# A change to a kernel

A Trainium2 kernel in raw Bass. Each change is traced through the code before it is run; then its result is given, and at the end why.

## The inputs

From the reference program:

~~~python
kernel_name = 'mk_xattn_seq_d1_seqx_r8_5d478d'
_drawn_inputs = setup_inputs
def setup_inputs(seed: int=0):
    np.random.seed(seed)
    _w = jnp.asarray
    def _rec_inputs():
        import jax
        import jax.numpy as jnp
        _rk = jax.random.key(seed)
        x = -0.0002928 + 1 * jax.random.normal(jax.random.fold_in(_rk, 1), (1, 1024, 128), jnp.float32)
        _lenS = 1024 - jax.random.randint(jax.random.fold_in(_rk, 7), (1,), 0, max(1, 1024 // 4) + 1, jnp.int32)
        _lenS2 = 6404 - jax.random.randint(jax.random.fold_in(_rk, 8), (1,), 0, max(1, 6404 // 4) + 1, jnp.int32)
        _ctx_1024P = jax.random.normal(jax.random.fold_in(_rk, 11), (1, 16, 128), jnp.float32)
        _ctx_1024c = jax.random.dirichlet(jax.random.fold_in(_rk, 511), 0.3 * jnp.ones((16,), jnp.float32), (1, 6404))
        _ctx_1024t = jnp.einsum('bsk,bkd->bsd', _ctx_1024c, _ctx_1024P)
        _ctx_1024t = _ctx_1024t * jax.lax.rsqrt(jnp.mean(jnp.square(_ctx_1024t)) + 1e-12) * 0.953939
        ctx_1024 = -1.39393e-06 + 0.999914 * (_ctx_1024t + 0.3 * jax.random.normal(jax.random.fold_in(_rk, 611), (1, 6404, 128), jnp.float32))
        return (x, ctx_1024)
    x, ctx_1024 = _rec_inputs()
    def _L0_xattn_setup():
        import jax, jax.numpy as jnp
        import numpy as np
        N_HEADS, D_MODEL, D_K, D_V = (16, 128, 64, 64)
        B, S = (2, 256)
        key = jax.random.key(seed)
        k = jax.random.split(key, 7)
        s = 1.0 / np.sqrt(D_MODEL)
        return {'input_Q': jax.random.normal(k[0], (B, S, D_MODEL), jnp.float32), 'input_K': jax.random.normal(k[1], (B, S, D_MODEL), jnp.float32), 'input_V': jax.random.normal(k[2], (B, S, D_MODEL), jnp.float32), 'W_Q': jax.random.normal(k[3], (D_MODEL, N_HEADS * D_K), jnp.float32) * s, 'W_K': jax.random.normal(k[4], (D_MODEL, N_HEADS * D_K), jnp.float32) * s, 'W_V': jax.random.normal(k[5], (D_MODEL, N_HEADS * D_V), jnp.float32) * s, 'W_O': jax.random.normal(k[6], (N_HEADS * D_V, D_MODEL), jnp.float32) * s}
    _L0_xattn_all = _L0_xattn_setup()
    _L0_xattn_in = {k: v for k, v in _L0_xattn_all.items() if k in ('W_Q', 'W_K', 'W_V', 'W_O')}
    del _L0_xattn_all
    return {'x': x, 'ctx_1024': ctx_1024, 'L0_xattn_W_Q': _L0_xattn_in['W_Q'], 'L0_xattn_W_K': _L0_xattn_in['W_K'], 'L0_xattn_W_V': _L0_xattn_in['W_V'], 'L0_xattn_W_O': _L0_xattn_in['W_O']}
def setup_inputs(seed=0):
    import zlib
    import numpy as np
    out = dict(_drawn_inputs(seed))
    spreads = {}
    factors = {}
    for name, (base, spread) in spreads.items():
        noise = np.random.default_rng([zlib.crc32(name.encode()), seed]).standard_normal(out[name].shape)
        drawn = base * np.exp(spread * noise) if base else spread * noise
        out[name] = jnp.asarray(drawn.astype(out[name].dtype))
    for name, factor in factors.items():
        out[name] = (out[name] * factor).astype(out[name].dtype)
    return out
~~~

## The kernel

This version passes the check below. Parts that the changes do not touch are left out, as marked.

~~~python
import concourse.bass as bass
from concourse import mybir
from contextlib import ExitStack
F32 = mybir.dt.float32
I32 = mybir.dt.int32
ALU = mybir.AluOpType
ACT = mybir.ActivationFunctionType
AX = mybir.AxisListType
def cross_attention_kernel(nc: bass.Bass, xT: bass.AP, x: bass.AP, ctxT: bass.AP, w_q: bass.AP,
                           w_k: bass.AP, w_v: bass.AP, w_o: bass.AP, out: bass.AP):
    D, NQ = xT.shape
    NK = ctxT.shape[1]
    HD = w_q.shape[1]
    DH = 64
    PAIRS = HD // (2 * DH)
    SCALE = float(DH) ** -0.5
    P = 128
    QH = 512
    NQH = NQ // QH
    QT = NQ // P
    PASSES = PAIRS * NQH
    CHUNKS = -(-NK // P)
    LAST_KEYS = NK - (CHUNKS - 1) * P
    FULL_CHUNKS = NK // P
    UNITS = PASSES * FULL_CHUNKS + 1
    LEFT = LAST_KEYS
    LEFT_AT = FULL_CHUNKS * P
    LEFT_ROWS = 2 * PAIRS * LEFT
    LEFT_STEP, LEFT_EXP_STEP = 40, 27
    LEFT_WORK = {15: "kl", 17: "vl", 19: "wt", 21: "gl", 23: "sl", 25: "vw"}
    Y_LEFT_STEP = 30
    LEFT_KINDS = ("kl", "vl", "wt", "gl", "sl", "vw", "yl")
    GROUPS = ((0, 1), (2, 3), (4, 5), (6,), (7,))
    EARLY_GROUPS = 2
    BLOCK = 4
    BK = BLOCK * P
    FULL_BLOCKS = NK // BK
    TAIL_KEYS = NK - FULL_BLOCKS * BK
    TAIL_CHUNKS = CHUNKS - FULL_BLOCKS * BLOCK
    TAIL_COLS = TAIL_CHUNKS * P
    BLOCKS = FULL_BLOCKS + 1
    KEY_COLS = CHUNKS * P
    TAIL_AT = FULL_BLOCKS * BK
    AHEAD = 2
    RING = 4
    EPS = 1e-5
    WARM_UP = 4
    SUM_MOST, SUM_LEAST = 1e20, 1e-20
    SQ = 32
    QUADS = P // SQ
    SQUARES = 2 * QH // SQ
    TURN_STEP, FOLD_STEP, INV_STEP = 2, 4, 9
    assert NQH == 2 and BLOCKS == 13 and TAIL_CHUNKS == 3 and QT == 8
    assert CHUNKS == FULL_CHUNKS + 1 and LEFT_ROWS == DH
    def chunks_of(t):
        return CHUNKS if t == PASSES - 1 else FULL_CHUNKS
    def place(u):
        t = min(u // FULL_CHUNKS, PASSES - 1)
        return t, u - t * FULL_CHUNKS
    def work_at(t, c):
        pair, h = t // 2, t % 2
        if t == 0 and c in LEFT_WORK:
            return (LEFT_WORK[c], 0, 0)
        if t == PASSES - 1 and c == Y_LEFT_STEP:
            return ("yl", 0, 0)
        if h == 0:
            if t == 0 and c in (0, 1, 7):
                return {0: ("k", 0, 1), 1: ("v", 0, 1), 7: ("q", 0, 1)}[c]
            at = c - 2 if t == 0 else c
            if at >= 0 and at % 4 == 0 and at // 4 + 2 < BLOCKS:
                return ("k", pair, at // 4 + 2)
            if at >= 2 and at % 4 == 2 and at // 4 + 2 < BLOCKS:
                return ("v", pair, at // 4 + 2)
        elif pair + 1 < PAIRS and c in (0, 36, 38, 40, 42, 44):
            n = (0, 36, 38, 40, 42, 44).index(c)
            return (("q", "q", "k", "v", "k", "v")[n], pair + 1, (0, 1, 0, 0, 1, 1)[n])
        return None
    FIRST = [("a", 0, 0), ("q", 0, 0), ("k", 0, 0), ("v", 0, 0)]
    WHOLE = FIRST[:2]
    COUNT = {}
    for found in FIRST + [work_at(t, c) for t in range(PASSES) for c in range(CHUNKS)] + [("d", PASSES - 1, 0)]:
        if found is not None:
            COUNT[found] = len(COUNT) + 1
    ctx = ExitStack()
    with ctx:
        def sb(name, shape, dt=F32):
            return ctx.enter_context(nc.sbuf_tensor(name, shape, dt))
        def pb(name, shape):
            return ctx.enter_context(nc.psum_tensor(name, shape, F32))
        def sem(name):
            return ctx.enter_context(nc.semaphore(name))
# ... lines 92 to 95 left out
        wk_sb = sb("wk_sb", [P, HD])
        wv_sb = sb("wv_sb", [P, HD])
        ctx_all = sb("ctx_all", [P, KEY_COLS])
        k_all = sb("k_all", [P, KEY_COLS])
        v_all = sb("v_all", [P, CHUNKS, 2 * DH])
# ... lines 101 to 111 left out
        inv_dram = nc.dram_tensor("inv_dram", [PASSES, 2 * QH], F32, kind="Internal").ap()
# ... lines 113 to 131 left out
        use_general = sb("use_general", [1, 1], I32)
        wq_turned = y
        g_row = k_all[:, 0:KEY_COLS]
        g_w = sb("g_w", [P, 3, 2 * DH])
        g_q = sb("g_q", [P, P])
        g_k = sb("g_k", [P, BK])
        g_v = sb("g_v", [P, 2 * DH])
        g_p = sb("g_p", [P, P])
        g_pT = sb("g_pT", [P, P])
        g_acc = sb("g_acc", [P, P])
        g_max = sb("g_max", [P, 1])
        g_bias = sb("g_bias", [P, 1])
        g_sum = sb("g_sum", [P, 1])
# ... lines 145 to 147 left out
        o_ps = pb("o_ps", [P, 2, QH])
        w_ps = pb("w_ps", [P, 2, QH])
# ... lines 150 to 154 left out
        chunk_loaded = sem("chunk_loaded")
        ctx_loaded = [sem(f"ctx_loaded{i}") for i in range(BLOCKS)]
        first_w_loaded = {kind: sem(f"first_w{kind}_loaded") for kind in "kqv"}
        rest_w_loaded = sem("rest_w_loaded")
        zeros_ready = sem("zeros_ready")
        consts_ready = sem("consts_ready")
        work_done = sem("work_done")
        first_copied = sem("first_copied")
        work_ready = sem("work_ready")
# ... lines 164 to 178 left out
        inv_written = sem("inv_written")
        inv_loaded = sem("inv_loaded")
        limits_done = sem("limits_done")
        left_zeroed = sem("left_zeroed")
        v_left_ready = sem("v_left_ready")
        left_ready = sem("left_ready")
        left_loaded = sem("left_loaded")
# ... lines 186 to 199 left out
        identity_ready = sem("identity_ready")
# ... lines 201 to 219 left out
        def part(n):
            return slice(n * DH, (n + 1) * DH)
# ... lines 222 to 225 left out
        def spread(buf, head):
            return buf.rearrange("p (n h k) -> p n h k", h=2, k=LEFT)[:, :, head, :]
        def spread_wide(head):
            return v_wide[part(head), :].rearrange("p (n m) -> p n m", n=PAIRS)[:, :, head * LEFT:(head + 1) * LEFT]
        def banks_of(found):
            if found == FIRST[0]:
                return [s_ps[:, 1, 0:QH], s_ps[:, 1, 0:QH]]
            if found in (FIRST[1], FIRST[3]):
                return [o_ps[:, 0, :], o_ps[:, 1, :]]
            return [w_ps[:, 0, :], w_ps[:, 1, :]]
        def first_key(found):
            return P if found == FIRST[2] else 0
        def pieces_of(found):
            one, two = banks_of(found)
            if found == FIRST[0]:
                return one[part(0), 0:P], k_all[part(0), 0:P], two[part(1), 0:P], k_all[part(1), 0:P]
            w = QH // 2
            return one[:, 0:w], q_sb[:, 0, 0:w], two[:, 0:w], q_sb[:, 0, w:QH]
        def target_of(found):
            kind, at, b = found
            if kind == "a":
                return k_all[:, 0:P], P
            if kind == "k":
                skip = first_key(found)
                return k_all[:, b * BK + skip:b * BK + cols_in(b, at)], cols_in(b, at) - skip
            if kind == "v":
                n = cols_in(b, at) // P
                return v_all[:, b * BLOCK:b * BLOCK + n, :].rearrange("p n d -> p (n d)"), cols_in(b, at)
            if kind == "q":
                return q_sb[:, at % 2, b * QH:(b + 1) * QH], QH
            return inv_sum[:, :], QH
        G_CHUNKS_TAIL = TAIL_CHUNKS
        TAIL_SLOT = FULL_BLOCKS
        G_BLOCKS = BLOCKS
        G_TAKES = G_BLOCKS + CHUNKS
# ... lines 261 to 271 left out
        def g_nothing(*_):
            pass
# ... lines 274 to 281 left out
        def _(sp):
# ... lines 283 to 297 left out
            def load_left(t):
                pair, h = t // 2, t % 2
                if t == 0:
                    sp.wait_ge(left_ready, 1)
                else:
                    sp.wait_ge(left_added, t)
                for head in range(2):
                    row = h * DH + (2 * pair + head) * LEFT
                    sp.dma_start(left_rows[:, head * QH:(head + 1) * QH], p_left[row:row + LEFT, :]).then_inc(left_loaded, 16)
            load_left(0)
            sp.wait_ge(left_zeroed, 2)
            for t in range(PASSES - 1):
                sp.wait_ge(quad_sums_ready, t + 1)
                for i in range(QUADS):
                    sp.dma_start(quad_rows[:, i, :], quad_sums[i * SQ:(i + 1) * SQ, :]).then_inc(quad_rows_loaded, 16)
                sp.wait_ge(inv_lines_ready, t + 1)
                sp.dma_start(inv_dram[t, :].rearrange("(j a) -> j a", a=SQ), inv_lines[:, :]).then_inc(inv_written, 16)
                sp.wait_ge(inv_written, 16 * (t + 1))
                if t > 0:
# ... lines 317 to 323 left out
                                 .partition_broadcast(LEFT)).then_inc(inv_left_loaded, 16)
                if t + 1 < PASSES - 1:
                    load_left(t + 1)
            def general():
                def load_weights(pair):
                    sp.wait_ge(g_taken, G_TAKES * 2 * QT * pair + 1)
                    for n, w in enumerate((w_q, w_k, w_v)):
                        sp.dma_start(g_w[:, n, :], w[:, bass.ds(pair * 2 * DH, 2 * DH)]).then_inc(g_w_loaded, 16)
                def load_blocks(pair, t, head, n):
                    for taken, step in ((0, 1), (G_BLOCKS, BLOCK)):
                        with sp.Fori(0, FULL_BLOCKS) as b:
                            sp.wait_ge(g_taken, G_TAKES * n + b * step + taken + 1)
                            sp.dma_start(ctx_all[:, 0:BK], ctxT[:, bass.ds(b * BK, BK)]).then_inc(g_ctx_loaded, 16)
                g_loops(sp, load_weights, g_nothing, load_blocks)
# ... lines 338 to 354 left out
        def _(pool):
# ... lines 356 to 360 left out
                                    base=0, pattern=[[-1, P]], channel_multiplier=1).then_inc(identity_ready, 1)
            nc.gpsimd.memset(v_wide[:, :], 0.0).then_inc(left_zeroed, 1)
            nc.gpsimd.memset(inv_left[:, :], 1.0).then_inc(left_zeroed, 1)
            for t in range(PASSES - 1):
                pair, h = t // 2, t % 2
                pool.wait_ge(o_a_ready, t + 1)
                pool.wait_ge(o_b_ready, t + 1)
                nc.gpsimd.tensor_tensor(out=o_b[:, :], in0=o_a[:, :], in1=o_b[:, :], op=ALU.add).then_inc(o_added, 1)
                pool.wait_ge(o_added, t + 1)
                pool.wait_ge(inv_loaded, 32 * (t + 1))
                nc.gpsimd.tensor_tensor(out=attn[:, pair, h * QH:(h + 1) * QH], in0=o_b[:, :], in1=inv_sum[:, :],
                                        op=ALU.mult).then_inc(norm_done, 1)
            pool.wait_ge(left_loaded, 32 * (PASSES - 1))
            pool.wait_ge(inv_left_loaded, 32 * (PASSES - 1))
            nc.gpsimd.tensor_tensor(out=p_left[:, :], in0=p_left[:, :], in1=inv_left[:, :],
                                    op=ALU.mult).then_inc(left_norm_done, 1)
        @block.tensor
        def _(pe):
            def scores(u):
                t, c = place(u)
                pair, h = t // 2, t % 2
                if u >= 2:
                    pe.wait_ge(probs_ready, u - 1)
                if u == 0:
                    pe.wait_ge(work_ready, COUNT["q", 0, 0])
                    pe.wait_ge(first_copied, COUNT["q", 0, 0])
                if c == 0 and u > 0:
                    pe.wait_ge(work_ready, COUNT["q", pair, h])
                if u == 1:
                    pe.wait_ge(work_ready, COUNT["k", 0, 0])
                if u > 0 and c % BLOCK == 0 and h == 0:
                    pe.wait_ge(work_ready, COUNT["k", pair, c // BLOCK])
                for half in range(2):
                    for head in range(2):
                        last = nc.tensor.matmul(s_ps[part(half), u % 2, head * QH:(head + 1) * QH],
# ... lines 396 to 398 left out
            def product(u):
                t, c = place(u)
                if c == 0 and t > 0:
                    pe.wait_ge(o_a_ready, t)
                    pe.wait_ge(o_b_ready, t)
                if c % BLOCK == 0 and t % 2 == 0:
                    pe.wait_ge(work_ready, COUNT["v", t // 2, c // BLOCK])
                pe.wait_ge(probs_ready, u + 1)
                for rows in range(2):
                    for head in range(2):
                        last = nc.tensor.matmul(o_ps[part(head), rows, :], v_all[part(rows), c, part(head)],
                                                probs[part(rows), u % RING, head * QH:(head + 1) * QH],
                                                start=(c == 0), stop=(c == chunks_of(t) - 1))
                last.then_inc(pv_done, 1)
            def work(found):
# ... lines 414 to 428 left out
                    return
                if found == FIRST[3]:
                    pe.wait_ge(first_copied, COUNT["q", 0, 0])
                    pe.wait_ge(work_ready, COUNT["q", 0, 0])
                if found not in FIRST:
                    pe.wait_ge(work_ready, COUNT[found] - 1)
                if kind in "kqv":
                    if at == 0:
                        pe.wait_ge(first_w_loaded[kind], 16)
# ... lines 438 to 457 left out
                for rows in range(2):
                    for head in range(2):
# ... lines 460 to 468 left out
                        n = target_of(found)[1]
                        last = nc.tensor.matmul(banks[rows][part(head), 0:n], weights, moving, start=True, stop=True)
                last.then_inc(work_done, 1)
            def left_work(found):
                kind = found[0]
                pe.wait_ge(work_ready, COUNT[found] - 1)
                pe.wait_ge(rest_w_loaded, 48)
                if kind in ("kl", "vl"):
                    pe.wait_ge(ctx_loaded[FULL_BLOCKS], 16)
                    w_sb = wk_sb if kind == "kl" else wv_sb
                    for pair in range(PAIRS):
                        for rows in range(2):
                            for head in range(2):
                                at = pair * P + head * DH
                                last = nc.tensor.matmul(w_ps[part(head), rows, pair * LEFT:(pair + 1) * LEFT],
                                                        w_sb[part(rows), at:at + DH], ctx_all[part(rows), LEFT_AT:NK],
                                                        start=True, stop=True)
                elif kind == "wt":
                    pe.wait_ge(identity_ready, 2)
                    for pair in range(PAIRS):
                        for rows in range(2):
                            for head in range(2):
                                at = pair * P + head * DH
                                last = nc.tensor.matmul(w_ps[part(head), rows, pair * DH:(pair + 1) * DH],
                                                        wq_sb[part(rows), at:at + DH], identity[part(rows), part(rows)],
                                                        start=True, stop=True)
                elif kind == "gl":
                    for pair in range(PAIRS):
                        for head in range(2):
                            for half in range(2):
                                last = nc.tensor.matmul(w_ps[part(half), head, pair * LEFT:(pair + 1) * LEFT],
                                                        wq_turned[part(head), pair, part(half)],
                                                        k_left[part(head), pair * LEFT:(pair + 1) * LEFT],
                                                        start=True, stop=True)
                elif kind == "sl":
                    for h in range(NQH):
                        pe.wait_ge(x_loaded[h], 16)
                    for rows in range(2):
                        for h in range(NQH):
                            last = nc.tensor.matmul(w_ps[part(h), rows, :], g_left[part(rows), :],
                                                    xT_sb[part(rows), h * QH:(h + 1) * QH], start=True, stop=True)
                elif kind == "yl":
                    pe.wait_ge(left_norm_done, 1)
                    for j in range(QT // 2):
                        for h in range(NQH):
                            for half in range(2):
                                at = j * P + half * DH
                                last = nc.tensor.matmul(w_ps[part(half), h, j * D:(j + 1) * D],
                                                        p_left[part(h), at:at + DH], vw_left[part(h), :],
                                                        start=True, stop=True)
                else:
                    pe.wait_ge(xres_loaded, 32)
                    for pair in range(PAIRS):
                        for rows in range(2):
                            for h in range(NQH):
                                if 2 * pair + h < PASSES - 1:
                                    last = nc.tensor.matmul(w_ps[part(h), rows, 0:D],
                                                            v_wide[part(rows), pair * LEFT_ROWS:(pair + 1) * LEFT_ROWS],
                                                            wo_sb[part(rows), pair, :], start=(pair == 0),
                                                            stop=(2 * (pair + 1) + h >= PASSES - 1))
                last.then_inc(work_done, 1)
# ... lines 530 to 538 left out
            for u in range(UNITS):
                if u + AHEAD < UNITS:
                    scores(u + AHEAD)
                found = work_at(*place(u))
                if found is not None and found[0] in LEFT_KINDS:
                    left_work(found)
                elif found is not None:
                    work(found)
                product(u)
            work(("d", PASSES - 1, 0))
            def project_output(t, pairs):
                for pair in pairs:
                    last = nc.tensor.matmul(y_ps[t], attn[:, pair, t * P:(t + 1) * P], wo_sb[:, pair, :],
                                            start=(pair == 0), stop=(pair == PAIRS - 1))
                return last
# ... lines 554 to 560 left out
            pe.wait_ge(last_norm_done, 1)
            project_output(4, [PAIRS - 1]).then_inc(y_done, 1)
            project_output(5, range(PAIRS)).then_inc(y_done, 1)
            pe.wait_ge(work_ready, COUNT["d", PASSES - 1, 0])
            project_output(6, range(PAIRS)).then_inc(y_done, 1)
            pe.wait_ge(y_taken, 2)
            pe.wait_ge(exact_ready, 1)
# ... lines 568 to 610 left out
        def _(act):
            def exps(u):
                if u >= RING:
                    act.wait_ge(pv_done, u - RING + 1)
                    act.wait_ge(sums_done, u - RING + 1)
                act.wait_ge(scores_ready, u + 1)
                nc.scalar.activation(probs[:, u % RING, :], s_ps[:, u % 2, :], ACT.Exp, scale=SCALE).then_inc(probs_ready, 1)
            def copy_first(found):
                mine, target, _, _ = pieces_of(found)
                act.wait_ge(work_done, COUNT[found])
                nc.scalar.activation(target, mine, ACT.Copy).then_inc(first_copied, 1)
            act.dma_start(wq_sb[:, 0:2 * DH], w_q[:, 0:2 * DH]).then_inc(first_w_loaded["q"], 16)
            act.dma_start(xT_sb[:, 0:QH], xT[:, 0:QH]).then_inc(x_loaded[0], 16)
            for found in WHOLE:
                copy_first(found)
            exps(0)
            exps(1)
            for u in range(UNITS):
                t, c = place(u)
                if u + AHEAD < UNITS:
                    exps(u + AHEAD)
                if t == 0 and c == LEFT_EXP_STEP:
                    act.wait_ge(work_ready, COUNT["sl", 0, 0])
                    nc.scalar.activation(p_left[:, :], p_left[:, :], ACT.Exp, scale=SCALE).then_inc(left_ready, 1)
                if c == chunks_of(t) - 1:
                    act.wait_ge(pv_done, u + 1)
# ... lines 637 to 639 left out
            def general():
                def head_of_tile(pair, t, head, n):
                    def copy_k(b, slot):
                        cols = TAIL_COLS if slot == TAIL_SLOT else BK
                        act.wait_ge(g_k_done, G_BLOCKS * n + b + 1)
                        nc.scalar.activation(g_k[:, 0:cols], kq_ps[:, 0:cols], ACT.Copy).then_inc(g_k_ready, 1)
                    g_blocks(act, copy_k)
                    act.wait_ge(g_row_step, 5 * n + 2)
                    nc.scalar.activation(g_row[:, 0:NK], g_row[:, 0:NK], ACT.Exp, bias=g_bias[:, 0:1], scale=SCALE,
                                         accum_out=g_sum[:, 0:1]).then_inc(g_exp_done, 1)
                    def copy_vp(b, slot):
                        for m in range(G_CHUNKS_TAIL if slot == TAIL_SLOT else BLOCK):
                            act.wait_ge(g_vp_done, CHUNKS * n + BLOCK * b + m + 1)
                            nc.scalar.activation(g_v[:, :], v_ps[:, 0:2 * DH], ACT.Copy)
                            nc.scalar.activation(g_pT[:, :], kq_ps[:, 0:P], ACT.Copy).then_inc(g_vp_ready, 1)
                    g_blocks(act, copy_vp)
                g_loops(act, g_nothing, g_nothing, head_of_tile)
# ... lines 657 to 670 left out
        def _(dve):
# ... lines 672 to 674 left out
            def add_banks(target, banks):
                return nc.vector.tensor_reduce(out=target, in_=banks.rearrange("p r n -> p n r"), axis=AX.X, op=ALU.add)
            def take(found):
                target, n = target_of(found)
                if found[0] == "d":
                    dve.wait_ge(norm_done, found[1])
                dve.wait_ge(work_done, COUNT[found])
                if found in WHOLE:
                    _, _, mine, target = pieces_of(found)
                    nc.vector.tensor_copy(target, mine).then_inc(work_ready, 1)
                    return
                banks = o_ps if found == FIRST[3] else w_ps
                add_banks(target, banks[:, :, 0:n]).then_inc(work_ready, 1)
            def add_sums(u):
                t, c = place(u)
                rows = LAST_KEYS if c == FULL_CHUNKS else P
                dve.wait_ge(probs_ready, u + 1)
                if c == 0:
                    nc.vector.tensor_copy(sums[:, t % 2, :], probs[:, u % RING, :]).then_inc(sums_done, 1)
                else:
                    dve.wait_ge(sums_done, u)
                    if t < PASSES - 1 and c == LEFT_STEP + AHEAD + 1:
                        dve.wait_ge(left_added, t + 1)
                    nc.vector.tensor_tensor(out=sums[0:rows, t % 2, :], in0=sums[0:rows, t % 2, :],
                                            in1=probs[0:rows, u % RING, :], op=ALU.add).then_inc(sums_done, 1)
# ... lines 700 to 762 left out
            for u in range(UNITS):
# ... lines 764 to 769 left out
                found = work_at(t, c)
                if found is not None and found[0] in LEFT_KINDS:
                    take_left(found)
                elif found is not None:
                    take(found)
                if u + AHEAD < UNITS:
                    add_sums(u + AHEAD)
# ... lines 777 to 786 left out
            dve.wait_ge(pv_done, UNITS)
            nc.vector.tensor_tensor(out=o_a[:, :], in0=o_a[:, :], in1=o_ps[:, 1, :], op=ALU.add).then_inc(o_added, 1)
            take(("d", last, 0))
            dve.wait_ge(work_ready, COUNT["d", last, 0])
            nc.vector.reciprocal(inv_sum[:, :], inv_sum[:, :]).then_inc(inv_ready, 1)
            dve.wait_ge(o_added, PASSES)
            dve.wait_ge(inv_ready, 1)
# ... lines 794 to 818 left out
                        nc.vector.tensor_scalar(out=y[:, t, :], in0=y[:, t, :], scalar1=mean_var[:, t, 0:1],
                                                scalar2=rstd[:, t:t + 1], op0=ALU.subtract,
                                                op1=ALU.mult).then_inc(ln_done, 1)
            dve.wait_ge(work_ready, COUNT["yl", 0, 0])
            layer_norm(0, (0, 1))
            for n in range(2):
                nc.vector.tensor_reduce(out=limits[:, n, last:PASSES], in_=inv_sum[:, :], axis=AX.X,
# ... lines 826 to 887 left out
def kernel(**inputs):
# ... lines 889 to 904 left out
    args = [nc.dram_tensor(n, a.shape, mb.dt.from_np(a.dtype), kind="ExternalInput").ap() for n, a in arrays.items()]
    out = nc.dram_tensor("out_0", x.shape, mb.dt.from_np(x.dtype), kind="ExternalOutput").ap()
# ... lines 907 to 910 left out
~~~

## The check

Each version is built for the chip and then run in the instruction-level simulator with its race detector on. The run must end, and the outputs must be finite and agree with the reference within bounds. A version can fail by a data race, a semaphore race, a deadlock, NaN or inf, wrong values, a read of memory that it has not written, or a refusal by the build. The simulator fills memory that was never written with NaN and refuses most reads of bytes that still belong to an earlier tile.

## Change 1, to the kernel above

~~~diff
--- before.py
+++ after.py
@@ -50,6 +50,11 @@
     QUADS = P // SQ
     SQUARES = 2 * QH // SQ
     TURN_STEP, FOLD_STEP, INV_STEP = 2, 4, 9
+    NEXT_STEPS = (0, 36, 38, 39, 40, 42, 43, 44)
+    KEY_OF = ((3, 2, 0, 1), (1, 0, 2, 3))
+    NORM_STEP, W_FORMS_STEP = 13, 20
+    LEFT_BEHIND = 7
+    FORM_COLS = 2 * 3 * P
     assert NQH == 2 and BLOCKS == 13 and TAIL_CHUNKS == 3 and QT == 8
     assert CHUNKS == FULL_CHUNKS + 1 and LEFT_ROWS == DH
     def chunks_of(t):
@@ -57,6 +62,14 @@
     def place(u):
         t = min(u // FULL_CHUNKS, PASSES - 1)
         return t, u - t * FULL_CHUNKS
+    def by_seven(pair, b):
+        return pair > 0 and 0 <= b < FULL_BLOCKS
+    def seven_index(pair, b):
+        return (pair - 1) * FULL_BLOCKS + b
+    def key_chunk(t, c, head):
+        if by_seven(t // 2, c // BLOCK):
+            return c - c % BLOCK + KEY_OF[head][c % BLOCK]
+        return c
     def work_at(t, c):
         pair, h = t // 2, t % 2
         if t == 0 and c in LEFT_WORK:
@@ -67,20 +80,24 @@
             if t == 0 and c in (0, 1, 7):
                 return {0: ("k", 0, 1), 1: ("v", 0, 1), 7: ("q", 0, 1)}[c]
             at = c - 2 if t == 0 else c
+            if by_seven(pair, at // 4 + 2) and at % 4 < 2:
+                return ("rk"[at % 4], pair, at // 4 + 2)
             if at >= 0 and at % 4 == 0 and at // 4 + 2 < BLOCKS:
                 return ("k", pair, at // 4 + 2)
             if at >= 2 and at % 4 == 2 and at // 4 + 2 < BLOCKS:
                 return ("v", pair, at // 4 + 2)
-        elif pair + 1 < PAIRS and c in (0, 36, 38, 40, 42, 44):
-            n = (0, 36, 38, 40, 42, 44).index(c)
-            return (("q", "q", "k", "v", "k", "v")[n], pair + 1, (0, 1, 0, 0, 1, 1)[n])
+        elif pair + 1 < PAIRS and c in NEXT_STEPS:
+            n = NEXT_STEPS.index(c)
+            return ("qqrkvrkv"[n], pair + 1, (0, 1, 0, 0, 0, 1, 1, 1)[n])
         return None
     FIRST = [("a", 0, 0), ("q", 0, 0), ("k", 0, 0), ("v", 0, 0)]
     WHOLE = FIRST[:2]
-    COUNT = {}
+    COUNT, READY = {}, {}
     for found in FIRST + [work_at(t, c) for t in range(PASSES) for c in range(CHUNKS)] + [("d", PASSES - 1, 0)]:
         if found is not None:
             COUNT[found] = len(COUNT) + 1
+            READY[found] = READY[before] + (before[0] != "r") if len(COUNT) > 1 else 1
+            before = found
     ctx = ExitStack()
     with ctx:
         def sb(name, shape, dt=F32):
@@ -132,13 +149,15 @@
         use_general = sb("use_general", [1, 1], I32)
         wq_turned = y
         g_row = k_all[:, 0:KEY_COLS]
-        g_w = sb("g_w", [P, 3, 2 * DH])
-        g_q = sb("g_q", [P, P])
-        g_k = sb("g_k", [P, BK])
-        g_v = sb("g_v", [P, 2 * DH])
-        g_p = sb("g_p", [P, P])
-        g_pT = sb("g_pT", [P, P])
-        g_acc = sb("g_acc", [P, P])
+        c_forms = sb("c_forms", [P, 2, FORM_COLS])
+        w_forms = sb("w_forms", [P, 6, 2 * DH])
+        crossed = sb("crossed", [P, BLOCK, P])
+        forms_dram = nc.dram_tensor("forms_dram", [FULL_BLOCKS, P, FORM_COLS], F32, kind="Internal").ap()
+        g_all = c_forms[:, :, :].rearrange("p s n -> p (s n)")
+        g_w = g_all[:, 0:3 * P].rearrange("p (n d) -> p n d", n=3)
+        g_q = g_all[:, 3 * P:4 * P]
+        g_k = g_all[:, 4 * P:4 * P + BK]
+        g_v, g_p, g_pT, g_acc = (g_all[:, n * P:(n + 1) * P] for n in range(8, 12))
         g_max = sb("g_max", [P, 1])
         g_bias = sb("g_bias", [P, 1])
         g_sum = sb("g_sum", [P, 1])
@@ -179,6 +198,16 @@
         inv_written = sem("inv_written")
         inv_loaded = sem("inv_loaded")
         limits_done = sem("limits_done")
+        turned_ctx_loaded = sem("turned_ctx_loaded")
+        c_form_step = sem("c_form_step")
+        c_forms_ready = sem("c_forms_ready")
+        c_forms_stored = [sem(f"c_forms_stored{i}") for i in range(2)]
+        c_forms_loaded = [sem(f"c_forms_loaded{i}") for i in range(2)]
+        turned_w_loaded = sem("turned_w_loaded")
+        w_forms_ready = sem("w_forms_ready")
+        crossed_ready = sem("crossed_ready")
+        crossed_summed = sem("crossed_summed")
+        seven_step = sem("seven_step")
         left_zeroed = sem("left_zeroed")
         v_left_ready = sem("v_left_ready")
         left_ready = sem("left_ready")
@@ -227,6 +256,16 @@
             return buf.rearrange("p (n h k) -> p n h k", h=2, k=LEFT)[:, :, head, :]
         def spread_wide(head):
             return v_wide[part(head), :].rearrange("p (n m) -> p n m", n=PAIRS)[:, :, head * LEFT:(head + 1) * LEFT]
+        def form(half, pair, b, i, n):
+            at = (3 * i + n) * P
+            return c_forms[part(half), seven_index(pair, b) % 2, at:at + P]
+        def w_form(half, n, i):
+            return w_forms[part(half), n, part(i)]
+        def seven_slots(b):
+            other = w_ps[:, 1 - b % 2, :].rearrange("p (n k) -> p n k", k=P)
+            pair_at, m1_at = (2, 1) if b % 2 == 0 else (0, 3)
+            return (w_ps[:, b % 2, :].rearrange("p (j s n) -> p j s n", j=2, s=2),
+                    other[:, pair_at:pair_at + 2, :], other[:, m1_at, :])
         def banks_of(found):
             if found == FIRST[0]:
                 return [s_ps[:, 1, 0:QH], s_ps[:, 1, 0:QH]]
@@ -304,12 +343,57 @@
                 for head in range(2):
                     row = h * DH + (2 * pair + head) * LEFT
                     sp.dma_start(left_rows[:, head * QH:(head + 1) * QH], p_left[row:row + LEFT, :]).then_inc(left_loaded, 16)
-            load_left(0)
+            def load_turned(b):
+                if b > 0:
+                    sp.wait_ge(c_forms_ready, b)
+                if b > 1:
+                    sp.wait_ge(c_forms_stored[b % 2], 16 * (b // 2))
+                for half in range(2):
+                    sp.dma_start(crossed[part(half), :, :].rearrange("p n k -> p (n k)"),
+                                 ctxT[part(1 - half), b * BK:(b + 1) * BK]).then_inc(turned_ctx_loaded, 16)
+                one = b % 2
+                sp.dma_start(c_forms[part(one), b % 2, :].rearrange("p (i f k) -> p i f k", i=2, f=3)[:, :, 2, :],
+                             ctxT[part(1 - one), b * BK:(b + 1) * BK].rearrange("p (i e k) -> p i e k", i=2, e=2)[:, :, 1, :]
+                             ).then_inc(turned_ctx_loaded, 16)
+            def store_forms(b):
+                sp.wait_ge(c_forms_ready, b + 1)
+                sp.dma_start(forms_dram[b, :, :], c_forms[:, b % 2, :]).then_inc(c_forms_stored[b % 2], 16)
+            def load_forms(pair, b):
+                n = seven_index(pair, b)
+                if n < 2:
+                    for slot in range(2):
+                        sp.wait_ge(c_forms_stored[slot], 16 * (FULL_BLOCKS // 2))
+                else:
+                    sp.wait_ge(work_done, COUNT["k", pair - (b < 2), (b - 2) % FULL_BLOCKS])
+                sp.dma_start(c_forms[:, n % 2, :], forms_dram[b, :, :]).then_inc(c_forms_loaded[n % 2], 16)
+            def load_turned_w(pair):
+                if pair > 1:
+                    sp.wait_ge(work_done, COUNT["k", pair - 1, FULL_BLOCKS - 1])
+                for half in range(2):
+                    sp.dma_start(w_forms[part(half), 0, :], w_k[part(1 - half), pair * P:(pair + 1) * P]
+                                 ).then_inc(turned_w_loaded, 16)
+            load_turned(0)
+            for b in range(FULL_BLOCKS):
+                if b == LEFT_BEHIND:
+                    load_left(0)
+                store_forms(b)
+                if b + 1 < FULL_BLOCKS:
+                    load_turned(b + 1)
             sp.wait_ge(left_zeroed, 2)
             for t in range(PASSES - 1):
+                pair, h = (t + 1) // 2, (t + 1) % 2
+                if h == 1 and pair + 1 < PAIRS:
+                    load_turned_w(pair + 1)
+                    for b in range(2):
+                        load_forms(pair + 1, b)
+                if h == 0:
+                    for b in range(2, 5):
+                        load_forms(pair, b)
                 sp.wait_ge(quad_sums_ready, t + 1)
                 for i in range(QUADS):
                     sp.dma_start(quad_rows[:, i, :], quad_sums[i * SQ:(i + 1) * SQ, :]).then_inc(quad_rows_loaded, 16)
+                if h == 0:
+                    load_forms(pair, 5)
                 sp.wait_ge(inv_lines_ready, t + 1)
                 sp.dma_start(inv_dram[t, :].rearrange("(j a) -> j a", a=SQ), inv_lines[:, :]).then_inc(inv_written, 16)
                 sp.wait_ge(inv_written, 16 * (t + 1))
@@ -324,6 +408,9 @@
                                  .partition_broadcast(LEFT)).then_inc(inv_left_loaded, 16)
                 if t + 1 < PASSES - 1:
                     load_left(t + 1)
+                if h == 0:
+                    for b in range(6, FULL_BLOCKS):
+                        load_forms(pair, b)
             def general():
                 def load_weights(pair):
                     sp.wait_ge(g_taken, G_TAKES * 2 * QT * pair + 1)
@@ -361,15 +448,76 @@
                                     base=0, pattern=[[-1, P]], channel_multiplier=1).then_inc(identity_ready, 1)
             nc.gpsimd.memset(v_wide[:, :], 0.0).then_inc(left_zeroed, 1)
             nc.gpsimd.memset(inv_left[:, :], 1.0).then_inc(left_zeroed, 1)
-            for t in range(PASSES - 1):
-                pair, h = t // 2, t % 2
+            def add_halves(t):
                 pool.wait_ge(o_a_ready, t + 1)
                 pool.wait_ge(o_b_ready, t + 1)
                 nc.gpsimd.tensor_tensor(out=o_b[:, :], in0=o_a[:, :], in1=o_b[:, :], op=ALU.add).then_inc(o_added, 1)
+            def norm(t):
+                pair, h = t // 2, t % 2
                 pool.wait_ge(o_added, t + 1)
                 pool.wait_ge(inv_loaded, 32 * (t + 1))
                 nc.gpsimd.tensor_tensor(out=attn[:, pair, h * QH:(h + 1) * QH], in0=o_b[:, :], in1=inv_sum[:, :],
                                         op=ALU.mult).then_inc(norm_done, 1)
+            def form_keys(b):
+                one, two = part(b % 2), part(1 - b % 2)
+                as_is = ctx_all[:, b * BK:(b + 1) * BK].rearrange("p (i e k) -> p i e k", i=2, e=2)
+                turned_ctx = crossed[:, :, :].rearrange("p (i e) k -> p i e k", i=2)
+                forms = c_forms[:, b % 2, :].rearrange("p (i f k) -> p i f k", i=2, f=3)
+                pool.wait_ge(ctx_loaded[b], 16)
+                pool.wait_ge(chunk_loaded, 16)
+                pool.wait_ge(turned_ctx_loaded, 48 * (b + 1))
+                if b > 0:
+                    pool.wait_ge(c_forms_ready, b)
+                nc.gpsimd.tensor_tensor(out=forms[one, :, 0:2, :], in0=as_is[one, :, :, :], in1=turned_ctx[one, :, :, :],
+                                        op=ALU.add).then_inc(c_form_step, 1)
+                pool.wait_ge(c_form_step, 3 * b + 1)
+                nc.gpsimd.tensor_tensor(out=forms[two, :, 0, :], in0=as_is[two, :, 1, :], in1=turned_ctx[two, :, 0, :],
+                                        op=ALU.subtract).then_inc(c_form_step, 1)
+                pool.wait_ge(c_form_step, 3 * b + 2)
+                nc.gpsimd.tensor_tensor(out=forms[two, :, 1, :], in0=as_is[two, :, 0, :], in1=as_is[two, :, 1, :],
+                                        op=ALU.add).then_inc(c_form_step, 1)
+                pool.wait_ge(c_form_step, 3 * b + 3)
+                nc.gpsimd.tensor_tensor(out=forms[two, :, 2, :], in0=turned_ctx[two, :, 0, :], in1=turned_ctx[two, :, 1, :],
+                                        op=ALU.add).then_inc(c_forms_ready, 1)
+            def form_weights(pair):
+                as_is, turned_w = wk_sb[:, pair * P:(pair + 1) * P], w_forms[:, 0, :]
+                pool.wait_ge(rest_w_loaded, 48)
+                pool.wait_ge(turned_w_loaded, 32 * pair)
+                nc.gpsimd.tensor_tensor(out=w_forms[:, 1, :], in0=turned_w, in1=as_is, op=ALU.subtract)
+                nc.gpsimd.tensor_tensor(out=w_forms[:, 2, :], in0=as_is, in1=turned_w, op=ALU.subtract)
+                for i in range(2):
+                    mine, other = part(i), part(1 - i)
+                    nc.gpsimd.tensor_tensor(out=w_forms[:, 3, mine], in0=turned_w[:, mine], in1=as_is[:, other],
+                                            op=ALU.subtract)
+                    nc.gpsimd.tensor_tensor(out=w_forms[:, 4, mine], in0=as_is[:, other], in1=as_is[:, mine],
+                                            op=ALU.subtract)
+                    last = nc.gpsimd.tensor_tensor(out=w_forms[:, 5, mine], in0=turned_w[:, mine], in1=turned_w[:, other],
+                                                   op=ALU.subtract)
+                last.then_inc(w_forms_ready, 1)
+            def sum_crossed(pair, b):
+                n = seven_index(pair, b)
+                pool.wait_ge(crossed_ready, 3 * (n + 1))
+                m4, m3, m1 = (1, 2, 3) if b % 2 == 0 else (2, 3, 1)
+                nc.gpsimd.tensor_tensor(out=crossed[:, m4, :], in0=crossed[:, m4, :], in1=crossed[:, 0, :],
+                                        op=ALU.subtract).then_inc(crossed_summed, 1)
+                nc.gpsimd.tensor_tensor(out=crossed[:, 0, :], in0=crossed[:, m3, :], in1=crossed[:, m1, :],
+                                        op=ALU.subtract).then_inc(crossed_summed, 1)
+            pool.wait_ge(identity_ready, 2)
+            pool.wait_ge(left_zeroed, 2)
+            for b in range(FULL_BLOCKS):
+                form_keys(b)
+            pool.wait_ge(c_forms_ready, FULL_BLOCKS)
+            for t in range(1, PASSES):
+                for c in range(FULL_CHUNKS):
+                    if c == 0:
+                        add_halves(t - 1)
+                    found = work_at(t, c)
+                    if found is not None and found[0] == "r":
+                        sum_crossed(found[1], found[2])
+                    if c == NORM_STEP:
+                        norm(t - 1)
+                    if c == W_FORMS_STEP and t % 2 == 1 and t // 2 + 1 < PAIRS:
+                        form_weights(t // 2 + 1)
             pool.wait_ge(left_loaded, 32 * (PASSES - 1))
             pool.wait_ge(inv_left_loaded, 32 * (PASSES - 1))
             nc.gpsimd.tensor_tensor(out=p_left[:, :], in0=p_left[:, :], in1=inv_left[:, :],
@@ -382,14 +530,14 @@
                 if u >= 2:
                     pe.wait_ge(probs_ready, u - 1)
                 if u == 0:
-                    pe.wait_ge(work_ready, COUNT["q", 0, 0])
+                    pe.wait_ge(work_ready, READY["q", 0, 0])
                     pe.wait_ge(first_copied, COUNT["q", 0, 0])
                 if c == 0 and u > 0:
-                    pe.wait_ge(work_ready, COUNT["q", pair, h])
+                    pe.wait_ge(work_ready, READY["q", pair, h])
                 if u == 1:
-                    pe.wait_ge(work_ready, COUNT["k", 0, 0])
+                    pe.wait_ge(work_ready, READY["k", 0, 0])
                 if u > 0 and c % BLOCK == 0 and h == 0:
-                    pe.wait_ge(work_ready, COUNT["k", pair, c // BLOCK])
+                    pe.wait_ge(work_ready, READY["k", pair, c // BLOCK])
                 for half in range(2):
                     for head in range(2):
                         last = nc.tensor.matmul(s_ps[part(half), u % 2, head * QH:(head + 1) * QH],
@@ -402,11 +550,12 @@
                     pe.wait_ge(o_a_ready, t)
                     pe.wait_ge(o_b_ready, t)
                 if c % BLOCK == 0 and t % 2 == 0:
-                    pe.wait_ge(work_ready, COUNT["v", t // 2, c // BLOCK])
+                    pe.wait_ge(work_ready, READY["v", t // 2, c // BLOCK])
                 pe.wait_ge(probs_ready, u + 1)
                 for rows in range(2):
                     for head in range(2):
-                        last = nc.tensor.matmul(o_ps[part(head), rows, :], v_all[part(rows), c, part(head)],
+                        last = nc.tensor.matmul(o_ps[part(head), rows, :],
+                                                v_all[part(rows), key_chunk(t, c, head), part(head)],
                                                 probs[part(rows), u % RING, head * QH:(head + 1) * QH],
                                                 start=(c == 0), stop=(c == chunks_of(t) - 1))
                 last.then_inc(pv_done, 1)
@@ -429,9 +578,9 @@
                     return
                 if found == FIRST[3]:
                     pe.wait_ge(first_copied, COUNT["q", 0, 0])
-                    pe.wait_ge(work_ready, COUNT["q", 0, 0])
+                    pe.wait_ge(work_ready, READY["q", 0, 0])
                 if found not in FIRST:
-                    pe.wait_ge(work_ready, COUNT[found] - 1)
+                    pe.wait_ge(work_ready, READY[found] - 1)
                 if kind in "kqv":
                     if at == 0:
                         pe.wait_ge(first_w_loaded[kind], 16)
@@ -469,9 +618,39 @@
                         n = target_of(found)[1]
                         last = nc.tensor.matmul(banks[rows][part(head), 0:n], weights, moving, start=True, stop=True)
                 last.then_inc(work_done, 1)
+            def seven_first(found):
+                _, pair, b = found
+                n, one, two = seven_index(pair, b), b % 2, 1 - b % 2
+                main, extra, m1 = seven_slots(b)
+                pe.wait_ge(work_ready, READY[found] - 1)
+                pe.wait_ge(w_forms_ready, pair)
+                pe.wait_ge(c_forms_loaded[n % 2], 16 * (n // 2 + 1))
+                for i in range(2):
+                    g = part(1 - i)
+                    nc.tensor.matmul(main[g, 0, 1, :], w_form(one, 0, 1 - i), form(one, pair, b, i, 0), start=True, stop=True)
+                    nc.tensor.matmul(extra[g, 0, :], w_form(two, 5, i), form(two, pair, b, i, 2), start=True, stop=True)
+                for i in range(2):
+                    h = part(i)
+                    at = pair * P + i * DH
+                    nc.tensor.matmul(main[h, 1, 1, :], wk_sb[part(one), at:at + DH], form(one, pair, b, i, 1),
+                                     start=True, stop=True)
+                    last = nc.tensor.matmul(m1[h, :], w_form(two, 3, i), form(two, pair, b, i, 0), start=True, stop=True)
+                last.then_inc(work_done, 1)
+            def seven_second(found):
+                _, pair, b = found
+                n, one, two = seven_index(pair, b), b % 2, 1 - b % 2
+                main, extra, _ = seven_slots(b)
+                for i in range(2):
+                    nc.tensor.matmul(extra[part(i), 1, :], w_form(two, 4, i), form(two, pair, b, i, 1), start=True, stop=True)
+                for i in range(2):
+                    at = b * BK + 2 * i * P
+                    nc.tensor.matmul(main[part(i), 1, 0, :], w_form(one, 1, i), form(one, pair, b, i, 2), start=True, stop=True)
+                    last = nc.tensor.matmul(main[part(1 - i), 0, 0, :], w_form(one, 2, 1 - i), ctx_all[part(one), at:at + P],
+                                            start=True, stop=True)
+                last.then_inc(work_done, 1)
             def left_work(found):
                 kind = found[0]
-                pe.wait_ge(work_ready, COUNT[found] - 1)
+                pe.wait_ge(work_ready, READY[found] - 1)
                 pe.wait_ge(rest_w_loaded, 48)
                 if kind in ("kl", "vl"):
                     pe.wait_ge(ctx_loaded[FULL_BLOCKS], 16)
@@ -542,6 +721,10 @@
                 found = work_at(*place(u))
                 if found is not None and found[0] in LEFT_KINDS:
                     left_work(found)
+                elif found is not None and found[0] == "r":
+                    seven_first(found)
+                elif found is not None and found[0] == "k" and by_seven(found[1], found[2]):
+                    seven_second(found)
                 elif found is not None:
                     work(found)
                 product(u)
@@ -561,7 +744,7 @@
             pe.wait_ge(last_norm_done, 1)
             project_output(4, [PAIRS - 1]).then_inc(y_done, 1)
             project_output(5, range(PAIRS)).then_inc(y_done, 1)
-            pe.wait_ge(work_ready, COUNT["d", PASSES - 1, 0])
+            pe.wait_ge(work_ready, READY["d", PASSES - 1, 0])
             project_output(6, range(PAIRS)).then_inc(y_done, 1)
             pe.wait_ge(y_taken, 2)
             pe.wait_ge(exact_ready, 1)
@@ -619,6 +802,18 @@
                 mine, target, _, _ = pieces_of(found)
                 act.wait_ge(work_done, COUNT[found])
                 nc.scalar.activation(target, mine, ACT.Copy).then_inc(first_copied, 1)
+            def cross(pair, b):
+                n = seven_index(pair, b)
+                act.wait_ge(work_done, COUNT["r", pair, b])
+                if n == 0:
+                    act.wait_ge(c_forms_ready, FULL_BLOCKS)
+                else:
+                    act.wait_ge(work_ready, READY["k", pair - (b == 0), (b - 1) % FULL_BLOCKS])
+                apart = w_ps[:, :, :].rearrange("p r (s k) -> p (r s) k", k=P)[:, 1 + b % 2 * 2:6 + b % 2 * 2:2, :]
+                for half in range(2):
+                    nc.scalar.activation(crossed[part(1 - half), 1:4, :], apart[part(half), :, :],
+                                         ACT.Copy).then_inc(crossed_ready, 1)
+                nc.scalar.activation(crossed[:, 0, :], seven_slots(b)[2], ACT.Copy).then_inc(crossed_ready, 1)
             act.dma_start(wq_sb[:, 0:2 * DH], w_q[:, 0:2 * DH]).then_inc(first_w_loaded["q"], 16)
             act.dma_start(xT_sb[:, 0:QH], xT[:, 0:QH]).then_inc(x_loaded[0], 16)
             for found in WHOLE:
@@ -629,8 +824,11 @@
                 t, c = place(u)
                 if u + AHEAD < UNITS:
                     exps(u + AHEAD)
+                found = work_at(t, c)
+                if found is not None and found[0] == "r":
+                    cross(found[1], found[2])
                 if t == 0 and c == LEFT_EXP_STEP:
-                    act.wait_ge(work_ready, COUNT["sl", 0, 0])
+                    act.wait_ge(work_ready, READY["sl", 0, 0])
                     nc.scalar.activation(p_left[:, :], p_left[:, :], ACT.Exp, scale=SCALE).then_inc(left_ready, 1)
                 if c == chunks_of(t) - 1:
                     act.wait_ge(pv_done, u + 1)
@@ -685,6 +883,21 @@
                     return
                 banks = o_ps if found == FIRST[3] else w_ps
                 add_banks(target, banks[:, :, 0:n]).then_inc(work_ready, 1)
+            def take_seven(found):
+                _, pair, b = found
+                n = seven_index(pair, b)
+                main, extra, _ = seven_slots(b)
+                target = k_all[:, b * BK:(b + 1) * BK].rearrange("p (j e k) -> p j e k", j=2, e=2)
+                both = crossed[:, 0:2, :] if b % 2 == 0 else crossed[:, 0:3:2, :]
+                dve.wait_ge(work_done, COUNT[found])
+                dve.wait_ge(crossed_summed, 2 * (n + 1))
+                nc.vector.tensor_tensor(out=target[:, :, 0, :], in0=both, in1=main[:, :, 0, :],
+                                        op=ALU.subtract).then_inc(seven_step, 1)
+                nc.vector.tensor_reduce(out=target[:, :, 1, :], in_=main.rearrange("p j s k -> p j k s"), axis=AX.X,
+                                        op=ALU.add)
+                dve.wait_ge(seven_step, n + 1)
+                nc.vector.tensor_tensor(out=target[:, :, 0, :], in0=target[:, :, 0, :], in1=extra,
+                                        op=ALU.subtract).then_inc(work_ready, 1)
             def add_sums(u):
                 t, c = place(u)
                 rows = LAST_KEYS if c == FULL_CHUNKS else P
@@ -770,7 +983,9 @@
                 found = work_at(t, c)
                 if found is not None and found[0] in LEFT_KINDS:
                     take_left(found)
-                elif found is not None:
+                elif found is not None and found[0] == "k" and by_seven(found[1], found[2]):
+                    take_seven(found)
+                elif found is not None and found[0] != "r":
                     take(found)
                 if u + AHEAD < UNITS:
                     add_sums(u + AHEAD)
@@ -787,7 +1002,7 @@
             dve.wait_ge(pv_done, UNITS)
             nc.vector.tensor_tensor(out=o_a[:, :], in0=o_a[:, :], in1=o_ps[:, 1, :], op=ALU.add).then_inc(o_added, 1)
             take(("d", last, 0))
-            dve.wait_ge(work_ready, COUNT["d", last, 0])
+            dve.wait_ge(work_ready, READY["d", last, 0])
             nc.vector.reciprocal(inv_sum[:, :], inv_sum[:, :]).then_inc(inv_ready, 1)
             dve.wait_ge(o_added, PASSES)
             dve.wait_ge(inv_ready, 1)
@@ -819,7 +1034,7 @@
                         nc.vector.tensor_scalar(out=y[:, t, :], in0=y[:, t, :], scalar1=mean_var[:, t, 0:1],
                                                 scalar2=rstd[:, t:t + 1], op0=ALU.subtract,
                                                 op1=ALU.mult).then_inc(ln_done, 1)
-            dve.wait_ge(work_ready, COUNT["yl", 0, 0])
+            dve.wait_ge(work_ready, READY["yl", 0, 0])
             layer_norm(0, (0, 1))
             for n in range(2):
                 nc.vector.tensor_reduce(out=limits[:, n, last:PASSES], in_=inv_sum[:, :], axis=AX.X,
~~~

### Trace

1. The hunks in order.
- Constants: `NEXT_STEPS`, `KEY_OF`, `NORM_STEP` 13, `W_FORMS_STEP` 20, `LEFT_BEHIND` 7, `FORM_COLS` 768.
- `by_seven`, `seven_index`, `key_chunk`; `work_at` gains kind "r"; `READY` counts `work_ready` without "r".
- New SBUF `c_forms`, `w_forms`, `crossed`, DRAM `forms_dram`; the `g_*` buffers become views of `c_forms`.
- Ten new semaphores; helpers `form`, `w_form`, `seven_slots` on `w_ps`.
- SP: `load_turned`, `store_forms`, `load_forms`, `load_turned_w`; `load_left(0)` moves to b = 7.
- Pool: `add_halves`, `norm`, `form_keys`, `form_weights`, `sum_crossed`.
- PE: `READY` in the waits, `key_chunk` in `product`, `seven_first`, `seven_second`.
- ACT: `cross`. DVE: `take_seven`.

2. Left out: `work`, `scores`, `take_left`, `load_ctx`, `fold_sums`, `general` and others in part; nothing below rests on their missing lines.

3. `READY`. With N = `READY` of the previous "v": "r" gets N+1, the following "k" also N+1, the next "v" N+2. `seven_first` waits `READY - 1` = N, the take of that "v". The take of "k" is the N+1st increment, and `scores` waits for exactly that. Steps 38/39/40 and 42/43/44 give r, k, v for blocks 0 and 1. In even passes after pass 0, c = 0, 1, 2 give r, k, v of block 2, c = 36, 37, 38 block 11, and c = 40 the ordinary "k" of block 12. The counts agree.

4. Space. Added per partition: 6144 + 3072 + 2048 = 11264 bytes. Removed: 1536 + 2048 + 5·512 = 6144. Growth is 5 KiB; the total cannot be formed. The views end at column 12·128 = 1536, the size of `g_all`.

5. `form_keys` against SP. `load_turned(b)` issues three DMAs and Pool waits 48(b+1); the next three are issued only after `c_forms_ready >= b+1`, so no later DMA fills the count. Slot b%2 is rewritten after `c_forms_stored[b % 2] >= 16 * (b // 2)`: b = 2 waits 16 on slot 0, the store of block 0; b = 11 waits 80 on slot 1, stores 1, 3, 5, 7, 9. Pool's writes follow through `turned_ctx_loaded`. The four Pool operations are chained by `c_form_step`, so `c_forms_ready` covers them all. Both halves get f = 0, 1, 2: `one` from the first add and the DMA, `two` from three operations.

6. `load_forms`. n = 0, 1 wait 96 on both slots, all twelve stores. For n ≥ 2 the wait is `work_done` of the "k" two blocks earlier, the last reader of the slot. PE waits `16 * (n // 2 + 1)`; load n+2 comes after that "k", so the count is unambiguous. Can SP stall PE? Iteration t = 1 runs during pass 2: loads of blocks 2 to 4 need k(1,0), k(1,1) from pass 1 and k(1,2) at c = 1. Block 5 needs k(1,3) at c = 5; block 6 is needed at c = 16, after `INV_STEP` 9 and `NORM_STEP` 13. `load_left(2)` needs `left_added >= 2`, added late in pass 1. Pool's `norm(1)` at c = 13 needs `inv_loaded`, issued before block 6. No cycle shows in the printed lines.

7. PSUM banks, even b: `main` is bank 0 of `w_ps`, `extra` slots 2 and 3 of bank 1, `m1` slot 1 of bank 1. `seven_first` with one = 0 writes bank 0 slots 1 and 3 from row tile 0, and bank 1 slots 2 and 1 from row tile 1. Each bank has one row tile within the block.

8. `cross(pair, b)` waits `work_done >= COUNT["r", pair, b]`, then reads `apart`: for even b flat slots `1:6:2` = 1, 3, 5, which are bank 0 slots 1 and 3 and bank 1 slot 1; for odd b slots 3, 5, 7. It then reads `m1`. Both banks are read, on all 128 partitions.

9. Does `seven_second` run beside those reads? It computes `n` and then issues matmuls with no `wait_ge` at all. It writes `extra[part(i), 1, :]` (bank 1 slot 3), `main[.., 1, 0, :]` (bank 0 slot 2) and `main[.., 0, 0, :]` (bank 0 slot 0): other columns, the same banks and quadrants that `cross` reads. The Trainium skill, PSUM — Partial Sum Buffer, states that two engines on one bank and quadrant collide even at disjoint columns. So an order is required; step 10 looks for an indirect one.

10. Let u be the step of "r". ACT order: `exps(u+2)`, `cross`, `exps(u+3)`. PE order: `scores(u+2)`, `seven_first`, `product(u)`, `scores(u+3)`, `seven_second`. `product(u)` waits `probs_ready >= u+1`. `scores(u+3)` waits `probs_ready >= (u+3) - 1 = u+2`. `exps(v)` is increment v+1, so u+2 is `exps(u+1)`, issued one step before `cross`. The first increment after `cross` is `exps(u+3)`, value u+4, which PE first awaits in `scores(u+5)`, after `seven_second`. First case: t = 1, c = 38, u = 88; `scores(91)` waits 90, `cross(1, 0)` stands after `exps(90)` (value 91) and before `exps(91)` (value 92). The `work_ready` waits in `scores` and `product` name earlier takes, none that follows this `crossed_summed`. `crossed_ready` is awaited only by Pool. PE's writes and ACT's reads of `w_ps` are unordered, at every one of the 84 blocks.

11. How close in time? `exps(u+2)` needs `scores(u+2)`, runs while PE does `seven_first` and `product(u)`, and `cross` follows; PE meanwhile does `scores(u+3)` and `seven_second` at once. The two overlap in time as well as in the ordering.

12. The rest of the chain. `take_seven` waits `work_done` of "k" and `crossed_summed >= 2(n+1)`, which follows `crossed_ready >= 3(n+1)`, so DVE's PSUM reads follow ACT's. The next PE writer, "v", waits the take. `cross` rewrites `crossed` after the previous take, or after `c_forms_ready >= 12` for n = 0.

13. `sum_crossed`, even b: the first operation reads `crossed[:, 0, :]` as `in1`; the second writes `crossed[:, 0, :]` with no wait between them. Each Q7 core handles the same 16 partitions in both, and the cross-core warning in the Trainium skill, GPSIMD Engine Reference, concerns partitions of another core. It is a write after a read without a semaphore, a second candidate of the same class, met just after `cross(1, 0)`.

14. `form_weights`. Only the last operation increments `w_forms_ready`; the operations write disjoint regions and read slot 0 and `wk_sb`. A core finishes its share in order and completion needs all eight cores, so the increment covers the earlier writes. `load_turned_w(pair)` rewrites slot 0 after k(pair−1, 11), and Pool's rewrite of slots 1 to 5 follows through `turned_w_loaded >= 32 * pair`.

15. `take_seven` operands: one PSUM input per instruction, both starting at partition 0. The reduce has no increment but precedes the third operation on DVE's in-order queue, and it writes `target[:, :, 1, :]`, which neither neighbour touches. `cross` shifts 64 partitions through dim 0 of its output. `KEY_OF` rows are permutations within a block, and blocks 12 and pair 0 keep c. The algebra of the seven products is not followed to the end, since an earlier fault decides.

16. Ranking. The unordered ACT read and PE write on the banks of `w_ps` (steps 9 to 11) exists on every schedule and first arises at pass 1, c = 38 to 39. The bytes are disjoint, so the failure is a bank conflict. The Pool pair of step 13 follows directly and is the same class. Nothing printed fails earlier. The version is expected to fail by a data race.

Verdict before the run: it fails with a data race (chance of passing: 24 in 100).

### Result

The version failed with a data race.

~~~text
PsumBankConflict: PSUM bank conflict (core 0): Activation READ(w_ps) and the earlier PE WRITE(w_ps) both use PSUM bank 6, partitions 0-31, and nothing orders them: the earlier instruction is PE instruction #1168 and engine Activation is only synchronized with PE instructions through #1157.
Prior Instruction I-2806 :  PE Matmult out=[dt.float32@w_ps_set+256:[[1024, 64], [1, 128]]] in=[dt.float32@c_forms_set+256:[[1536, 64], [1, 128]], dt.float32@w_forms_set+128:[[768, 64], [1, 64]]] start_tensor_calc=True stop_tensor_calc=True tile_size=(64, 64) tile_position=(0, 0) 
Current Instruction I-14096 : ACT Activation wait:S[c_forms_ready]>=12 out=[dt.float32@crossed_set+32896:[[512, 64], [1, 384]]] in=[dt.float32@w_ps_set+128:[[1024, 64], [256, 3], [1, 128]], 0, 1, 0] func=ActivationFunctionType.Copy  update:S[crossed_ready]++1
~~~

## Trying a fix

Steps 9 to 11 found this: PE #1168 is `seven_second` writing `main[part(0), 1, 0, :]` (`w_ps_set+256`), and I-14096 is the first `cross` read, n = 0. `seven_second` must await all three `crossed_ready` increments per block; no other printed reader lacks such a wait.

~~~diff
--- before.py
+++ after.py
@@ -641,4 +641,5 @@
                 n, one, two = seven_index(pair, b), b % 2, 1 - b % 2
                 main, extra, _ = seven_slots(b)
+                pe.wait_ge(crossed_ready, 3 * (n + 1))
                 for i in range(2):
                     nc.tensor.matmul(extra[part(i), 1, :], w_form(two, 4, i), form(two, pair, b, i, 1), start=True, stop=True)
~~~

Three increments per block make 3(n+1) the end of this block's ACT reads. Later increments need the next `seven_first`, behind this wait in the PE queue, so the count is clean. `cross` needs only `seven_first` and earlier takes, and ACT's preceding `exps` needs scores already issued, so no cycle appears. The Pool write after read of step 13 stays on the same cores in order. Hidden faults in the left-out lines or the algebra remain possible. Chance of passing: 83 in 100.

The patched version failed with a data race.

~~~text
RaceCondition: Single-core race (core 0)
WRITE(crossed) without proper synchronization with prior op READ(crossed) which is Pool instruction #70, but this WRITE is only synchronized with Pool instructions through #69.
Prior Instruction I-915 :  PL TensorTensor wait:S[crossed_ready]>=3 out=[dt.float32@crossed_set+128:[[512, 128], [1, 128]]] in=[dt.float32@crossed_set+128:[[512, 128], [1, 128]], dt.float32@crossed_set:[[512, 128], [1, 128]]] op=AluOpType.subtract  update:S[crossed_summed]++1
Current Instruction I-916 :  PL TensorTensor out=[dt.float32@crossed_set:[[512, 128], [1, 128]]] in=[dt.float32@crossed_set+256:[[512, 128], [1, 128]], dt.float32@crossed_set+384:[[512, 128], [1, 128]]] op=AluOpType.subtract  update:S[crossed_summed]++1
~~~

### A second try, on top of the first

The first fault is gone, and the one it hid now shows: the Pool pair of step 13, which the first try wrongly took as safe because both operations use the same cores. I-915 is Pool #70, the first subtraction of `sum_crossed` with n = 0 and even b, waiting `crossed_ready >= 3`; it reads `crossed[:, 0, :]` as `in1`. I-916 writes that slot with no wait, so it is synchronized only through #69. Change 1 brought the pair in, and odd b has the same overlap. Before it the sum stands at 2n, so 2n + 1 is the first subtraction. A wait between the two on `crossed_summed` serves every block. The unchained Pool operations in `form_weights` write disjoint regions that none of them reads, so they need no wait between them.

~~~diff
--- before.py
+++ after.py
@@ -501,4 +501,5 @@
                 nc.gpsimd.tensor_tensor(out=crossed[:, m4, :], in0=crossed[:, m4, :], in1=crossed[:, 0, :],
                                         op=ALU.subtract).then_inc(crossed_summed, 1)
+                pool.wait_ge(crossed_summed, 2 * n + 1)
                 nc.gpsimd.tensor_tensor(out=crossed[:, 0, :], in0=crossed[:, m3, :], in1=crossed[:, m1, :],
                                         op=ALU.subtract).then_inc(crossed_summed, 1)
~~~

The read of slot 0 now completes before its write. The uncounted second increment comes after the wait, and earlier blocks' increments precede the DVE take that `cross` awaits, so the count is clean. Pool waits only on its own issued operation, so no deadlock arises. `form_weights` and `take_seven` put an increment only on the last of some operations, and a stricter reading of these, or a fault in left-out lines, remains the risk. Chance of passing: 84 in 100.

The patched version passed the check.

The patched version passes in the simulator and was not run on a chip. Together the two waits cure what the check reports; the Pool wait was not run alone. `seven_second` no longer overlaps `cross`, and Pool's second subtraction no longer overlaps the first. The first try's "no other printed reader lacks such a wait" is false of Pool: nothing awaited its read of `crossed[:, 0, :]` before the overwrite. Its "`cross` needs only `seven_first` and earlier takes" leaves out `c_forms_ready >= 12`, which the first `cross` also awaits; the passing run met no deadlock there.

## Why change 1 failed

The rule, stated by the message and by the Trainium skill, PSUM — Partial Sum Buffer: two engines on one bank and quadrant need an order even at disjoint columns. On a chip an overlap in time raises a collision error and the reader mostly gets wrong data, and nothing in the failing version prevents that overlap.

Before the change, the printed `work`, outside `FIRST`, and `left_work` waited on `work_ready` for the take of the work before them. The change puts a second write stage behind "r", whose result ACT reads before any take does, and gives that stage no wait.

The second run adds a rule of the check: a Pool instruction that overwrites bytes an earlier Pool instruction reads must be ordered after its completion. Program order does not count there, even where each core serves the same 16 partitions in both. No run shows that this pair goes wrong on a chip. Each core starts the second subtraction only after its own share of the first, on the same partitions, so the Pool wait may only quiet the check.

The trace in hindsight. Steps 9 and 10 decided it, by the right cause; u = 88 and the values 90, 91, 92 recount correctly. Step 13 named the second fault that the check reports: with the first wait alone, the version failed on that Pool pair.

Step 1 is false in "Ten new semaphores": ten names, twelve semaphores, since `c_forms_stored` and `c_forms_loaded` are two each. It is also too wide in "the `g_*` buffers become views of `c_forms`": `g_row`, `g_max`, `g_bias` and `g_sum` stay as they were. Step 2 is false in "nothing below rests on their missing lines": step 6 places `left_added` and the `inv_loaded` loads by left-out lines. Step 3 is false for block 0 in "the take of that "v"": the work before "r" at c = 38 is the "q" of c = 36, so `seven_first` waits for that take; the counts still agree. Step 11, the overlap in time, is a guess, not run.

The patched version settles that the space total of step 4 fits and, in the simulator only, that no deadlock of the kind sought in step 6 arises, and that the algebra left open in step 15 agrees with the reference within the bounds.

To carry over. Where two engines access PSUM, map every slice to its bank and quadrant. Where both use the same bank and quadrant, check that the later access waits, directly or through other waits, for the earlier one to finish. Disjoint columns do not replace the wait. Check as well each buffer that one Pool instruction reads and a later one overwrites: under this check, program order on Pool does not replace a wait either.
